# Retention of the per-pair running minima across trips of the hand-synchronised attention loop in a fused GNN + tree-FFN kernel

A Trainium2 kernel in raw Bass, reviewed for correctness before it was run.

## The reference

~~~python
import numpy as np
import jax
import jax.numpy as jnp
def _softmax(x, axis=-1):
    return jax.nn.softmax(x, axis=axis)
def _gelu(x):
    return jax.nn.gelu(x, approximate=True)
def _silu(x):
    return jax.nn.silu(x)
def _sigmoid(x):
    return jax.nn.sigmoid(x)
def _layernorm(x, axis=-1, eps=1e-05):
    m = jnp.mean(x, axis=axis, keepdims=True)
    v = jnp.var(x, axis=axis, keepdims=True)
    return (x - m) / jnp.sqrt(v + eps)
def _scatter_add(tgt, idx, src, axis=0):
    return tgt.at[idx].add(src)
def _segment_sum(src, seg, n):
    return jax.ops.segment_sum(src, seg, n)
kernel_name = 'mk_adj_ffn_d1_adj_r2_9a0968'
def setup_inputs(seed: int=0):
    np.random.seed(seed)
    _w = jnp.asarray
    def _rec_inputs():
        import jax
        import jax.numpy as jnp
        _gk = jax.random.key(seed)
        x = -0.001547 + 1.001 * jax.random.normal(jax.random.fold_in(_gk, 1), (512, 128), jnp.float32)
        _w = (1.0 + jnp.arange(512, dtype=jnp.float32)) ** (-0.5)
        _w = _w / _w.mean()
        _pij = jnp.clip(0.03125 * _w[:, None] * _w[None, :], 0.0, 1.0)
        _a = jax.random.uniform(jax.random.fold_in(_gk, 2), (512, 512)) < _pij
        adj = _a.astype(jnp.int32)
        return (x, adj)
    x, adj = _rec_inputs()
    def _L0_gnn_setup():
        import jax, jax.numpy as jnp
        import numpy as np
        BT, BN, D, H = (512, 512, 128, 8)
        DH = D // H
        key = jax.random.key(seed)
        ks = jax.random.split(key, 16)
        s = 1.0 / np.sqrt(D)
        return {'h_target': jax.random.normal(ks[0], (BT, D), jnp.float32), 'h_neigh': jax.random.normal(ks[1], (BN, D), jnp.float32), 'adjacency': jax.random.randint(ks[2], (BT, BN), 0, 2, jnp.int32), 'edge_types': jax.random.randint(ks[3], (BT, BN), 0, 2, jnp.int32), 'Wq': jax.random.normal(ks[4], (D, D), jnp.float32) * s, 'bq': jnp.zeros((D,), jnp.float32), 'Wk': jax.random.normal(ks[5], (D, D), jnp.float32) * s, 'bk': jnp.zeros((D,), jnp.float32), 'Wv': jax.random.normal(ks[6], (D, D), jnp.float32) * s, 'bv': jnp.zeros((D,), jnp.float32), 'Wo': jax.random.normal(ks[7], (D, D), jnp.float32) * s, 'bo': jnp.zeros((D,), jnp.float32), 'E': jax.random.normal(ks[8], (2, D), jnp.float32)}
    _L0_gnn_all = _L0_gnn_setup()
    _L0_gnn_in = {k: v for k, v in _L0_gnn_all.items() if k in ('h_neigh', 'Wq', 'bq', 'Wk', 'bk', 'Wv', 'bv', 'Wo', 'bo', 'E')}
    del _L0_gnn_all
    def _L0_ffn_setup():
        import jax, jax.numpy as jnp
        import numpy as np
        INPUT_WIDTH = 128
        DEPTH = 7
        OUTPUT_WIDTH = 128
        N_NODES = 2 ** (DEPTH + 1) - 1
        key = jax.random.key(seed)
        k_x, k_w1, k_w2 = jax.random.split(key, 3)
        init1 = 1.0 / np.sqrt(INPUT_WIDTH)
        x = jax.random.normal(k_x, (2, 512, INPUT_WIDTH), dtype=jnp.float32)
        w1s = jax.random.uniform(k_w1, (N_NODES, INPUT_WIDTH), jnp.float32, -init1, init1)
        b1s = jnp.zeros((N_NODES,), jnp.float32)
        w2s = jax.random.uniform(k_w2, (N_NODES, INPUT_WIDTH, OUTPUT_WIDTH), jnp.float32, -init1, init1)
        b2s = jnp.zeros((N_NODES, OUTPUT_WIDTH), jnp.float32)
        return {'x': x, 'w1s': w1s, 'b1s': b1s, 'w2s': w2s, 'b2s': b2s}
    _L0_ffn_all = _L0_ffn_setup()
    _L0_ffn_in = {k: v for k, v in _L0_ffn_all.items() if k in ('w1s', 'b1s', 'w2s', 'b2s')}
    del _L0_ffn_all
    return {'x': x, 'adj': adj, 'L0_gnn_h_neigh': _L0_gnn_in['h_neigh'], 'L0_gnn_Wq': _L0_gnn_in['Wq'], 'L0_gnn_bq': _L0_gnn_in['bq'], 'L0_gnn_Wk': _L0_gnn_in['Wk'], 'L0_gnn_bk': _L0_gnn_in['bk'], 'L0_gnn_Wv': _L0_gnn_in['Wv'], 'L0_gnn_bv': _L0_gnn_in['bv'], 'L0_gnn_Wo': _L0_gnn_in['Wo'], 'L0_gnn_bo': _L0_gnn_in['bo'], 'L0_gnn_E': _L0_gnn_in['E'], 'L0_ffn_w1s': _L0_ffn_in['w1s'], 'L0_ffn_b1s': _L0_ffn_in['b1s'], 'L0_ffn_w2s': _L0_ffn_in['w2s'], 'L0_ffn_b2s': _L0_ffn_in['b2s']}
def reference(x, adj, L0_gnn_h_neigh, L0_gnn_Wq, L0_gnn_bq, L0_gnn_Wk, L0_gnn_bk, L0_gnn_Wv, L0_gnn_bv, L0_gnn_Wo, L0_gnn_bo, L0_gnn_E, L0_ffn_w1s, L0_ffn_b1s, L0_ffn_w2s, L0_ffn_b2s):
    import jax
    import jax.numpy as jnp
    def _L0_gnn_ref(h_target, h_neigh, adjacency, edge_types, Wq, bq, Wk, bk, Wv, bv, Wo, bo, E):
        import jax, jax.numpy as jnp
        import numpy as np
        BT, BN, D, H = (512, 512, 128, 8)
        DH = D // H
        Bt, d = h_target.shape
        Bn = h_neigh.shape[0]
        msg = h_neigh[None, :, :] + E[edge_types]
        q = (h_target @ Wq.T + bq).reshape(Bt, H, DH)
        k = (msg @ Wk.T + bk).reshape(Bt, Bn, H, DH)
        v = (msg @ Wv.T + bv).reshape(Bt, Bn, H, DH)
        scores = jnp.einsum('bhd,bnhd->bhn', q, k) / np.sqrt(DH).astype(np.float32)
        mask = adjacency[:, None, :] == 0
        scores = jnp.where(mask, jnp.float32(-1000000000.0), scores)
        attn = jax.nn.softmax(scores, axis=-1)
        attn = jnp.where(mask, jnp.float32(0.0), attn)
        out = jnp.einsum('bhn,bnhd->bhd', attn, v).reshape(Bt, d)
        return out @ Wo.T + bo
    def _L0_ffn_ref(x, w1s, b1s, w2s, b2s):
        import jax, jax.numpy as jnp
        import numpy as np
        INPUT_WIDTH = 128
        DEPTH = 7
        OUTPUT_WIDTH = 128
        N_NODES = 2 ** (DEPTH + 1) - 1
        B, S, D = x.shape
        flat_x = x.reshape(B * S, D)
        T = flat_x.shape[0]
        current = jnp.zeros((T,), dtype=jnp.int32)
        all_nodes = []
        all_logits = []
        for _ in range(DEPTH + 1):
            all_nodes.append(current)
            score = jnp.einsum('td,td->t', flat_x, w1s[current]) + b1s[current]
            all_logits.append(score)
            choice = ((jnp.sign(score) + 1.0) / 2.0).astype(jnp.int32)
            current = current * 2 + choice + 1
        logits = jnp.stack(all_logits, axis=1)
        path_weights = jax.nn.gelu(jnp.abs(logits), approximate=False)
        out = jnp.zeros((T, OUTPUT_WIDTH), dtype=x.dtype)
        for i in range(DEPTH + 1):
            nodes_i = all_nodes[i]
            t_i = jnp.einsum('td,tdo->to', flat_x, w2s[nodes_i]) + b2s[nodes_i]
            out = out + t_i * path_weights[:, i][:, None]
        return out.reshape(B, S, OUTPUT_WIDTH)
    x = x + _L0_gnn_ref(_layernorm(x, axis=-1), L0_gnn_h_neigh, adj, adj, L0_gnn_Wq, L0_gnn_bq, L0_gnn_Wk, L0_gnn_bk, L0_gnn_Wv, L0_gnn_bv, L0_gnn_Wo, L0_gnn_bo, L0_gnn_E)
    x = x + _L0_ffn_ref(_layernorm(x, axis=-1)[None], L0_ffn_w1s, L0_ffn_b1s, L0_ffn_w2s, L0_ffn_b2s)[0]
    return x
_drawn_inputs = setup_inputs
def setup_inputs(seed=0):
    import zlib
    import numpy as np
    out = dict(_drawn_inputs(seed))
    spreads = {'L0_gnn_bq': (0.0, 0.1),
     'L0_gnn_bk': (0.0, 0.1),
     'L0_gnn_bv': (0.0, 0.1),
     'L0_gnn_bo': (0.0, 0.1),
     'L0_ffn_b1s': (0.0, 0.1),
     'L0_ffn_b2s': (0.0, 0.1)}
    factors = {}
    for name, (base, spread) in spreads.items():
        noise = np.random.default_rng([zlib.crc32(name.encode()), seed]).standard_normal(out[name].shape)
        drawn = base * np.exp(spread * noise) if base else spread * noise
        out[name] = jnp.asarray(drawn.astype(out[name].dtype))
    for name, factor in factors.items():
        out[name] = (out[name] * factor).astype(out[name].dtype)
    return out
~~~

## The kernel before

This version failed with a data race:

~~~text
RaceCondition: Single-core race (core 0)
WRITE(negmax_cur) without proper synchronization with prior op READ(negmax_cur) which is DVE instruction #64, but this WRITE is only synchronized with DVE instructions through #63.
Prior Instruction I-1055 : DVE TensorCopy out=[dt.float32@negmax_set:R[DVE_tmp_1060][[32, 128], [1, 16]]] in=[dt.float32@negmax_cur_set:[[16, 128], [1, 16]]]  update:S[max_kept]++1
Current Instruction I-926 : DVE TENSOR_TENSOR_REDUCE_ADD_MIN out=[dt.float32@prob_set:[[2048, 128], [1, 512]], dt.float32@negmax_cur_set:[[16, 128], [1, 1]]] in=[dt.float32@s_ps_set:[[2048, 128], [1, 512]], dt.float32@mask_set:[[1024, 128], [1, 512]], 300000000000000000000000000000000000000, 1] isa_opcode=174 verify=True op_name=TENSOR_TENSOR_REDUCE_ADD_MIN rd1_en=True subdim=0 shape=CustomDveShape.TTSS imm2=0.0 row=1 perf_max=0 stateful=False 
~~~

~~~python
from contextlib import ExitStack
import concourse.bass as bass
from concourse import mybir
F32 = mybir.dt.float32
I32 = mybir.dt.int32
ALU = mybir.AluOpType
ACT = mybir.ActivationFunctionType
P = 128
N_TOK = 512
N_NEIGH = 512
D = 128
HEADS = 8
DH = D // HEADS
TILES = N_TOK // P
NT = N_NEIGH // P
DEPTH = 7
LEVELS = DEPTH + 1
NODES = 2 ** LEVELS - 1
NODES_PAD = 2 ** LEVELS
QUAD = 32
GROUP = P // QUAD
GROUPS = HEADS // GROUP
EPS = 1e-5
MASKED = 1e9
SCALE = float(DH) ** -0.5
RING = 4
DVE_HEADS = (0, 2, 4, 6, 7)
ACT_HEADS = (1, 3, 5)
PAIR = 2
UNITS = PAIR * HEADS
W2_PARTS = 4
NPG = 4
NODE_GROUPS = NODES_PAD // NPG
def nth(t, unit):
    return UNITS * (t + 1) + unit + 1
def wait_moved(eng, moved_dve, moved_act, t, unit):
    turn, unit = (t, unit) if unit >= 0 else (t - 1, unit + UNITS)
    tile, h = divmod(unit, HEADS)
    sem, mine = (moved_dve, DVE_HEADS) if h in DVE_HEADS else (moved_act, ACT_HEADS)
    eng.wait_ge(sem, PAIR * len(mine) * (turn + 1) + len(mine) * tile + mine.index(h) + 1)
def gnn_ffn_kernel(nc, x, adj, neigh_t, w_t, bq, bk, bv, bo, edge, w1_t, b1, w2_t, b2, out):
    with ExitStack() as ctx:
        def sb(name, shape, dt=F32):
            return ctx.enter_context(nc.sbuf_tensor(name, shape, dt))
        def ps(name):
            return ctx.enter_context(nc.psum_tensor(name, [P, 512], F32))
        def sem(name):
            return ctx.enter_context(nc.semaphore(name))
        w2 = sb("w2", [P, NODES_PAD, D])
        x_sb = sb("x_sb", [P, TILES, D])
        adj_sb = sb("adj_sb", [P, TILES, N_NEIGH], I32)
        mask_all = adj_sb[:].bitcast(F32)
        mask = sb("mask", [P, PAIR, N_NEIGH])
        neigh = sb("neigh", [P, N_NEIGH])
        msg = sb("msg", [P, N_NEIGH])
        w_sb = sb("w_sb", [P, 4, D])
        w_pad = sb("w_pad", [P, 2, GROUPS * P])
        rows = sb("rows", [6, P])
        cols = sb("cols", [P, 6])
        vrow = sb("vrow", [1, 4 * 256])
        w1_sb = sb("w1_sb", [P, NODES_PAD])
        b2_sb = sb("b2_sb", [P, 2, D])
        ident = sb("ident", [P, P])
        ones = sb("ones", [1, P])
        mhalf = sb("mhalf", [P, TILES])
        stats = sb("stats", [P, TILES, 6])
        mv = sb("mv", [P, TILES, 2])
        veps = sb("veps", [P, TILES])
        rstd = sb("rstd", [P, TILES])
        h_sb = sb("h_sb", [P, TILES, D])
        h_t = sb("h_t", [P, N_TOK])
        q_t = sb("q_t", [P, GROUPS, N_TOK])
        k_t = sb("k_t", [P, GROUPS, N_NEIGH])
        q_cur = sb("q_cur", [P, PAIR, GROUPS, P])
        v_sb = sb("v_sb", [P, NT, D])
        prob = sb("prob", [P, RING, N_NEIGH])
        prob_t = sb("prob_t", [P, 2, NT, P])
        negmax_cur = sb("negmax_cur", [P, PAIR, HEADS])
        negmax = sb("negmax", [P, TILES, HEADS])
        psums = sb("psums", [P, TILES, HEADS])
        live = sb("live", [P, TILES, HEADS])
        o_sb = sb("o_sb", [P, TILES, D])
        o_t = sb("o_t", [P, N_TOK])
        x1 = sb("x1", [P, TILES, D])
        right = sb("right", [P, TILES, NODES_PAD])
        path = sb("path", [P, TILES, NODES_PAD])
        coef = sb("coef", [P, TILES, NODES_PAD])
        coef_t = prob[:, 0:2, :]
        s_ps = ctx.enter_context(nc.psum_tensor("s_ps", [P, GROUP, 512], F32))
        turn_ps = [ps(f"turn_ps{i}") for i in range(2)]
        o_ps = ps("o_ps")
        misc_ps = ps("misc_ps")
        x_in, adj_in, w_in, neigh_in = sem("x_in"), sem("adj_in"), sem("w_in"), sem("neigh_in")
        bias_in, w1_in = sem("bias_in"), sem("w1_in")
        w2_in = [sem(f"w2_in{i}") for i in range(W2_PARTS)]
        rows_zero, consts, mask_ready, vstep, wpad_ready = (
            sem("rows_zero"), sem("consts"), sem("mask_ready"), sem("vstep"), sem("wpad_ready"))
        veps_ready, rstd_ready, h_ready = sem("veps_ready"), sem("rstd_ready"), sem("h_ready")
        pe_setup, dve_setup = sem("pe_setup"), sem("dve_setup")
        q_copied, scored, masked, exped, turned, moved_dve, moved_act, summed = (
            sem("q_copied"), sem("scored"), sem("masked"), sem("exped"), sem("turned"),
            sem("moved_dve"), sem("moved_act"), sem("summed"))
        pe_tail, dve_tail, act_tail = sem("pe_tail"), sem("dve_tail"), sem("act_tail")
        max_kept, mask_built = sem("max_kept"), sem("mask_built")
        noded, weighed = sem("noded"), sem("weighed")
        final, stored = sem("final"), sem("stored")
        block = ctx.enter_context(nc.Block())
        @block.sync
        def _(sp):
            sp.dma_start(x_sb[:], x.rearrange("(t p) d -> p t d", p=P)).then_inc(x_in, 16)
            sp.dma_start(neigh[:], neigh_t).then_inc(neigh_in, 16)
            sp.dma_start(adj_sb[:], adj.rearrange("(t p) n -> p t n", p=P)).then_inc(adj_in, 16)
            sp.dma_start(w1_sb[:, 0:NODES], w1_t).then_inc(w1_in, 16)
            per = NODES_PAD // W2_PARTS
            for i in range(W2_PARTS):
                n0, n1 = i * per, min((i + 1) * per, NODES)
                sp.dma_start(w2[:, n0:n1, :], w2_t[:, n0 * D:n1 * D].rearrange("p (n o) -> p n o", o=D)
                             ).then_inc(w2_in[i], 16)
            sp.wait_ge(final, 1)
            sp.dma_start(out.rearrange("(t p) d -> p t d", p=P), x1[:]).then_inc(stored, 16)
            sp.wait_ge(stored, 16)
        @block.gpsimd
        def _(pool):
            nc.gpsimd.memset(rows[:], 0.0).then_inc(rows_zero, 1)
            nc.gpsimd.memset(b2_sb[:], 0.0).then_inc(rows_zero, 1)
            nc.gpsimd.memset(ident[:], 0.0).then_inc(consts, 1)
            pool.wait_ge(consts, 1)
            nc.gpsimd.affine_select(out=ident[:], in_=ident[:], compare_op=ALU.not_equal, fill=1.0,
                                    base=0, pattern=[[-1, P]], channel_multiplier=1).then_inc(consts, 1)
            nc.gpsimd.memset(ones[:], 1.0).then_inc(consts, 1)
            nc.gpsimd.memset(mhalf[:], -0.5).then_inc(consts, 1)
            nc.gpsimd.memset(w_pad[:], 0.0).then_inc(wpad_ready, 1)
            pool.wait_ge(wpad_ready, 1)
            pool.wait_ge(w_in, 16)
            for i in range(2):
                nc.gpsimd.tensor_copy(w_pad[:, i, :].rearrange("p (h c) -> p h c", c=QUAD)[:, :, 0:DH],
                                      w_sb[:, i, :].rearrange("p (h c) -> p h c", c=DH)
                                      ).then_inc(wpad_ready, 1)
            pool.wait_ge(veps_ready, 1)
            nc.gpsimd.tensor_tensor(rstd[:], veps[:], mhalf[:], ALU.pow).then_inc(rstd_ready, 1)
            nc.gpsimd.memset(w2[:, NODES:NODES_PAD, :], 0.0).then_inc(consts, 1)
            nc.gpsimd.memset(coef[:, :, NODES:NODES_PAD], 0.0).then_inc(consts, 1)
            nc.gpsimd.memset(path[:, :, 0:1], 1.0).then_inc(consts, 1)
            pool.wait_ge(adj_in, 16)
            nc.gpsimd.tensor_scalar(mask_all[:], adj_sb[:], 0.0, MASKED, ALU.is_equal, ALU.mult
                                    ).then_inc(mask_built, 1)
            pool.wait_ge(mask_built, 1)
            pool.wait_ge(dve_setup, 6)
            with pool.Fori(0, TILES // PAIR) as t:
                for s in range(PAIR):
                    pool.wait_ge(scored, nth(t, HEADS * (s + 1) - 1 - UNITS))
                    nc.gpsimd.tensor_copy(q_cur[:, s], q_t[:, :, bass.ds(t * (PAIR * P) + s * P, P)]
                                          ).then_inc(q_copied, 1)
                    pool.wait_ge(masked, nth(t, HEADS * (s + 1) - 1 - UNITS))
                    nc.gpsimd.tensor_copy(mask[:, s], mask_all[:, bass.ds(t * PAIR + s, 1), :
                                          ].rearrange("p a n -> p (a n)")).then_inc(mask_ready, 1)
            pool.wait_ge(veps_ready, 2)
            nc.gpsimd.tensor_tensor(rstd[:], veps[:], mhalf[:], ALU.pow).then_inc(rstd_ready, 1)
        @block.scalar
        def _(act):
            act.dma_start(w_sb[:], w_t.rearrange("p (m o) -> p m o", m=4)).then_inc(w_in, 16)
            act.dma_start(vrow[:, 0:D], bv.rearrange("(a n) -> a n", a=1)).then_inc(bias_in, 16)
            act.dma_start(vrow[:, D:2 * D], bo.rearrange("(a n) -> a n", a=1)).then_inc(bias_in, 16)
            act.dma_start(vrow[:, 2 * D:2 * D + NODES], b1.rearrange("(a n) -> a n", a=1)).then_inc(bias_in, 16)
            act.wait_ge(rows_zero, 2)
            act.dma_start(b2_sb[:, 0, :], b2[0:P, :]).then_inc(bias_in, 16)
            act.dma_start(b2_sb[0:NODES - P, 1, :], b2[P:NODES, :]).then_inc(bias_in, 16)
            for i, b in enumerate((bq, bk)):
                act.dma_start(rows[2 * i:2 * i + 2, :].rearrange("g (j c) -> g j c", c=QUAD)[:, :, 0:DH],
                              b.rearrange("(g j c) -> g j c", g=GROUPS, c=DH)).then_inc(bias_in, 16)
            act.dma_start(rows[4:6, :], edge).then_inc(bias_in, 16)
            act.preload_act_table(ACT.Exp)
            with act.Fori(0, TILES // PAIR) as t:
                for u in range(UNITS):
                    s, h = divmod(u, HEADS)
                    act.wait_ge(masked, nth(t, u))
                    nc.scalar.activation(prob[:, u % RING, :], prob[:, u % RING, :], ACT.Exp,
                                         bias=negmax_cur[:, s, h:h + 1], scale=-1.0,
                                         accum_out=psums[:, bass.ds(t * PAIR + s, 1), h:h + 1
                                                         ].rearrange("p a b -> p (a b)")).then_inc(exped, 1)
                    if (u - 1) % HEADS in ACT_HEADS and u >= 1:
                        act.wait_ge(turned, nth(t, u - 1))
                        act.wait_ge(summed, nth(t, u - 3))
                        nc.scalar.activation(prob_t[:, (u - 1) % 2].rearrange("p m t -> p (m t)"),
                                             turn_ps[(u - 1) % 2][:], ACT.Copy).then_inc(moved_act, 1)
            act.wait_ge(pe_tail, 5)
            nc.scalar.activation(coef[:, :, 0:NODES], s_ps[:, :, 0:NODES], ACT.Abs).then_inc(act_tail, 1)
            act.wait_ge(act_tail, 1)
            nc.scalar.activation(coef[:, :, 0:NODES], coef[:, :, 0:NODES], ACT.Gelu).then_inc(act_tail, 1)
        @block.tensor
        def _(pe):
            pe.wait_ge(consts, 4)
            pe.wait_ge(bias_in, 16 * 8)
            nc.tensor.transpose(misc_ps[:, 0:6], rows[:], ident[0:6, 0:6]).then_inc(pe_setup, 1)
            pe.wait_ge(h_ready, 1)
            for t in range(TILES):
                last = nc.tensor.transpose(turn_ps[0][:, t * P:(t + 1) * P], h_sb[:, t, :], ident[:])
            last.then_inc(pe_setup, 1)
            pe.wait_ge(wpad_ready, 3)
            pe.wait_ge(dve_setup, 2)
            for g in range(GROUPS):
                last = nc.tensor.matmul(s_ps[:, g, :], w_pad[:, 1, g * P:(g + 1) * P], msg[:],
                                        start=True, stop=True)
            last.then_inc(pe_setup, 1)
            for m in range(NT):
                nc.tensor.matmul(turn_ps[1][:, m * D:(m + 1) * D], msg[:, m * P:(m + 1) * P], w_sb[:, 2, :],
                                 start=True, stop=False)
                last = nc.tensor.matmul(turn_ps[1][:, m * D:(m + 1) * D], ones[:], vrow[:, 0:D],
                                        start=False, stop=True)
            last.then_inc(pe_setup, 1)
            pe.wait_ge(dve_setup, 3)
            for g in range(GROUPS):
                last = nc.tensor.matmul(s_ps[:, 2 + g, :], w_pad[:, 0, g * P:(g + 1) * P], h_t[:],
                                        start=True, stop=True)
            last.then_inc(pe_setup, 1)
            pe.wait_ge(dve_setup, 7)
            with pe.Fori(0, TILES // PAIR) as t:
                def scores(u):
                    s, h = divmod(u, HEADS)
                    g, j = divmod(h, GROUP)
                    lo = QUAD * j
                    if h == 0:
                        pe.wait_ge(q_copied, PAIR * t + s + 1)
                    pe.wait_ge(masked, nth(t, u - GROUP))
                    nc.tensor.matmul(s_ps[:, j, :], q_cur[lo:lo + DH, s, g, :], k_t[lo:lo + DH, g, :],
                                     start=True, stop=True).then_inc(scored, 1)
                def weighted_values(u):
                    s, h = divmod(u, HEADS)
                    wait_moved(pe, moved_dve, moved_act, t, u)
                    for m in range(NT):
                        last = nc.tensor.matmul(o_ps[:, bass.ds(t * (PAIR * D) + (s * D + h * DH), DH)],
                                                prob_t[:, u % 2, m, :],
                                                v_sb[:, m, h * DH:(h + 1) * DH],
                                                start=(m == 0), stop=(m == NT - 1))
                    last.then_inc(summed, 1)
                for u in range(GROUP):
                    scores(u)
                for u in range(UNITS):
                    pe.wait_ge(exped, nth(t, u))
                    wait_moved(pe, moved_dve, moved_act, t, u - 2)
                    for m in range(NT):
                        last = nc.tensor.transpose(turn_ps[u % 2][:, m * P:(m + 1) * P],
                                                   prob[:, u % RING, m * P:(m + 1) * P], ident[:])
                    last.then_inc(turned, 1)
                    if u + GROUP < UNITS:
                        scores(u + GROUP)
                    if u >= 1:
                        weighted_values(u - 1)
                weighted_values(UNITS - 1)
            pe.wait_ge(dve_tail, 3)
            for t in range(TILES):
                last = nc.tensor.transpose(turn_ps[0][:, t * P:(t + 1) * P], o_sb[:, t, :], ident[:])
            last.then_inc(pe_tail, 1)
            pe.wait_ge(dve_tail, 4)
            for t in range(TILES):
                nc.tensor.matmul(misc_ps[:, t * D:(t + 1) * D], o_t[:, t * P:(t + 1) * P], w_sb[:, 3, :],
                                 start=True, stop=False)
                last = nc.tensor.matmul(misc_ps[:, t * D:(t + 1) * D], ones[:], vrow[:, D:2 * D],
                                        start=False, stop=True)
            last.then_inc(pe_tail, 1)
            pe.wait_ge(h_ready, 2)
            for t in range(TILES):
                last = nc.tensor.transpose(turn_ps[1][:, t * P:(t + 1) * P], h_sb[:, t, :], ident[:])
            last.then_inc(pe_tail, 1)
            pe.wait_ge(dve_tail, 6)
            pe.wait_ge(w1_in, 16)
            for t in range(TILES):
                nc.tensor.matmul(s_ps[:, t, 0:NODES], h_t[:, t * P:(t + 1) * P], w1_sb[:, 0:NODES],
                                 start=True, stop=False)
                last = nc.tensor.matmul(s_ps[:, t, 0:NODES], ones[:], vrow[:, 2 * D:2 * D + NODES],
                                        start=False, stop=True)
                last.then_inc(pe_tail, 1) if t == 0 else None
            last.then_inc(pe_tail, 1)
            pe.wait_ge(dve_tail, 7)
            for c in range(2):
                for t in range(TILES):
                    last = nc.tensor.transpose(turn_ps[c][:, t * P:(t + 1) * P], coef[:, t, c * P:(c + 1) * P],
                                               ident[:])
            last.then_inc(pe_tail, 1)
            pe.wait_ge(dve_tail, 9)
            for t in range(TILES):
                for c in range(2):
                    last = nc.tensor.matmul(misc_ps[:, t * D:(t + 1) * D], coef_t[:, c, t * P:(t + 1) * P],
                                            b2_sb[:, c, :], start=(c == 0), stop=(c == 1))
            last.then_inc(pe_tail, 1)
            for i in range(W2_PARTS):
                pe.wait_ge(w2_in[i], 16)
            pe.wait_ge(consts, 7)
            with pe.Fori(0, NODE_GROUPS) as g:
                for t in range(TILES):
                    pe.wait_ge(weighed, NPG * TILES * g + t + 1)
                    nc.tensor.matmul(s_ps[:, t, :], h_t[:, t * P:(t + 1) * P],
                                     w2[:, bass.ds(g * NPG, NPG), :].rearrange("p n o -> p (n o)"),
                                     start=True, stop=True).then_inc(noded, 1)
        @block.vector
        def _(dve):
            steps = [0]
            def then(ins):
                steps[0] += 1
                ins.then_inc(vstep, 1)
                dve.wait_ge(vstep, steps[0])
            def normalise(src, nth):
                for t in range(TILES):
                    ins = nc.vector.bn_stats(stats[:, t, :], src[:, t, :])
                then(ins)
                for t in range(TILES):
                    ins = nc.vector.bn_aggr(mv[:, t, :], stats[:, t, :])
                then(ins)
                nc.vector.tensor_scalar(veps[:], mv[:, :, 1], EPS, None, ALU.add).then_inc(veps_ready, 1)
                dve.wait_ge(rstd_ready, nth)
                for t in range(TILES):
                    ins = nc.vector.tensor_scalar(h_sb[:, t, :], src[:, t, :], mv[:, t, 0:1],
                                                  rstd[:, t:t + 1], ALU.subtract, ALU.mult)
                ins.then_inc(h_ready, 1)
            for unit_sem in (scored, masked, exped, turned, summed):
                dve.sem_inc(unit_sem, UNITS)
            dve.sem_inc(moved_dve, PAIR * len(DVE_HEADS))
            dve.sem_inc(moved_act, PAIR * len(ACT_HEADS))
            dve.sem_inc(weighed, TILES)
            dve.wait_ge(x_in, 16)
            normalise(x_sb, 1)
            dve.wait_ge(pe_setup, 1)
            nc.vector.tensor_copy(cols[:], misc_ps[:, 0:6]).then_inc(dve_setup, 1)
            dve.wait_ge(dve_setup, 1)
            dve.wait_ge(neigh_in, 16)
            nc.vector.tensor_scalar(msg[:], neigh[:], cols[:, 5:6], None, ALU.add).then_inc(dve_setup, 1)
            dve.wait_ge(pe_setup, 2)
            nc.vector.tensor_copy(h_t[:], turn_ps[0][:]).then_inc(dve_setup, 1)
            dve.wait_ge(pe_setup, 3)
            for g in range(GROUPS):
                ins = nc.vector.tensor_scalar(k_t[:, g, :], s_ps[:, g, :], cols[:, 2 + g:3 + g], None, ALU.add)
            ins.then_inc(dve_setup, 1)
            dve.wait_ge(pe_setup, 4)
            nc.vector.tensor_copy(v_sb[:], turn_ps[1][:].rearrange("p (m d) -> p m d", d=D)).then_inc(dve_setup, 1)
            dve.wait_ge(pe_setup, 5)
            for g in range(GROUPS):
                ins = nc.vector.tensor_scalar(q_t[:, g, :], s_ps[:, 2 + g, :], cols[:, g:g + 1], -SCALE,
                                              ALU.add, ALU.mult)
            ins.then_inc(dve_setup, 2)
            with dve.Fori(0, TILES // PAIR) as t:
                for u in range(UNITS + 1):
                    s, h = divmod(u, HEADS)
                    if u < UNITS:
                        if h == 0:
                            dve.wait_ge(mask_ready, PAIR * t + s + 1)
                        dve.wait_ge(scored, nth(t, u))
                        dve.wait_ge(turned, nth(t, u - RING))
                        dve.nop(nofuse=True)
                        nc.vector.tensor_tensor_reduce(out=prob[:, u % RING, :], in0=s_ps[:, h % GROUP, :],
                                                       in1=mask[:, s, :], scale=1.0, scalar=3.0e38,
                                                       op0=ALU.add, op1=ALU.min,
                                                       accum_out=negmax_cur[:, s, h:h + 1]).then_inc(masked, 1)
                    if u >= 1 and (u - 1) % HEADS in DVE_HEADS:
                        dve.wait_ge(turned, nth(t, u - 1))
                        dve.wait_ge(summed, nth(t, u - 3))
                        nc.vector.tensor_copy(prob_t[:, (u - 1) % 2].rearrange("p m t -> p (m t)"),
                                              turn_ps[(u - 1) % 2][:]).then_inc(moved_dve, 1)
                dve.wait_ge(masked, nth(t, UNITS - 1))
                nc.vector.tensor_copy(negmax[:, bass.ds(t * PAIR, PAIR), :], negmax_cur[:]).then_inc(max_kept, 1)
            dve.wait_ge(exped, UNITS + HEADS * TILES)
            dve.wait_ge(max_kept, TILES // PAIR)
            nc.vector.reciprocal(psums[:], psums[:]).then_inc(dve_tail, 1)
            nc.vector.tensor_scalar(live[:], negmax[:], 0.5 * MASKED, None, ALU.is_lt).then_inc(dve_tail, 1)
            dve.wait_ge(dve_tail, 2)
            then(nc.vector.tensor_tensor(live[:], live[:], psums[:], ALU.mult))
            dve.wait_ge(summed, UNITS + HEADS * TILES)
            nc.vector.tensor_tensor(o_sb[:].rearrange("p t (h c) -> p (t h) c", c=DH),
                                    o_ps[:].rearrange("p (h c) -> p h c", c=DH),
                                    live[:].rearrange("p t h -> p (t h)").unsqueeze(2).to_broadcast(
                                        [P, TILES * HEADS, DH]), ALU.mult).then_inc(dve_tail, 1)
            dve.wait_ge(pe_tail, 1)
            nc.vector.tensor_copy(o_t[:], turn_ps[0][:]).then_inc(dve_tail, 1)
            dve.wait_ge(pe_tail, 2)
            nc.vector.tensor_tensor(x1[:], x_sb[:], misc_ps[:].rearrange("p (t d) -> p t d", d=D), ALU.add
                                    ).then_inc(dve_tail, 1)
            dve.wait_ge(dve_tail, 5)
            normalise(x1, 2)
            dve.wait_ge(pe_tail, 3)
            nc.vector.tensor_copy(h_t[:], turn_ps[1][:]).then_inc(dve_tail, 1)
            dve.wait_ge(pe_tail, 5)
            dve.wait_ge(consts, 7)
            then(nc.vector.tensor_scalar(right[:, :, 0:NODES], s_ps[:, :, 0:NODES], 0.0, None, ALU.is_gt))
            for l in range(DEPTH):
                n, at = 2 ** l, 2 ** l - 1
                child = path[:, :, 2 * at + 1:2 * at + 1 + 2 * n].rearrange("p t (n c) -> p t n c", c=2)
                then(nc.vector.tensor_tensor(child[:, :, :, 1], path[:, :, at:at + n],
                                             right[:, :, at:at + n], ALU.mult))
                then(nc.vector.tensor_tensor(child[:, :, :, 0], path[:, :, at:at + n],
                                             child[:, :, :, 1], ALU.subtract))
            dve.wait_ge(act_tail, 2)
            nc.vector.tensor_tensor(coef[:, :, 0:NODES], coef[:, :, 0:NODES], path[:, :, 0:NODES], ALU.mult
                                    ).then_inc(dve_tail, 1)
            dve.wait_ge(pe_tail, 6)
            for c in range(2):
                nc.vector.tensor_copy(coef_t[:, c, :], turn_ps[c][:]).then_inc(dve_tail, 1)
            dve.wait_ge(pe_tail, 7)
            then(nc.vector.tensor_tensor(x1[:], x1[:], misc_ps[:].rearrange("p (t d) -> p t d", d=D), ALU.add))
            with dve.Fori(0, NODE_GROUPS) as g:
                for i in range(NPG):
                    for t in range(TILES):
                        if i == 0:
                            dve.wait_ge(noded, TILES * g + t + 1)
                        dve.wait_ge(weighed, NPG * TILES * g + TILES * i + t + 1)
                        nc.vector.scalar_tensor_tensor(out=x1[:, t, :], in0=s_ps[:, t, i * D:(i + 1) * D],
                                                       scalar=coef[:, t, bass.ds(g * NPG + i, 1)],
                                                       in1=x1[:, t, :], op0=ALU.mult, op1=ALU.add
                                                       ).then_inc(weighed, 1)
            dve.wait_ge(weighed, TILES * (NODES_PAD + 1))
            dve.sem_inc(final, 1)
_INS = ("x", "adj", "neigh_t", "w_t", "bq", "bk", "bv", "bo", "edge", "w1_t", "b1", "w2_t", "b2")
def kernel(**inputs):
    import numpy as np
    import concourse.bacc as bacc
    from concourse.bass_utils import run_bass_kernel_spmd as run
    g = {k: np.asarray(v) for k, v in inputs.items()}
    laid = {
        "x": g["x"],
        "adj": g["adj"],
        "neigh_t": g["L0_gnn_h_neigh"].T,
        "w_t": np.concatenate([g[f"L0_gnn_W{m}"].T for m in "qkvo"], axis=1),
        "bq": g["L0_gnn_bq"], "bk": g["L0_gnn_bk"], "bv": g["L0_gnn_bv"], "bo": g["L0_gnn_bo"],
        "edge": g["L0_gnn_E"],
        "w1_t": g["L0_ffn_w1s"].T,
        "b1": g["L0_ffn_b1s"],
        "w2_t": g["L0_ffn_w2s"].transpose(1, 0, 2).reshape(D, NODES * D),
        "b2": g["L0_ffn_b2s"],
    }
    nc = bacc.Bacc("TRN2", target_bir_lowering=False, num_devices=1)
    arrays, args = {}, []
    for name in _INS:
        a = np.ascontiguousarray(laid[name])
        arrays[f"in_{name}"] = a
        args.append(nc.dram_tensor(f"in_{name}", a.shape, mybir.dt.from_np(a.dtype), kind="ExternalInput").ap())
    args.append(nc.dram_tensor("out_x", (N_TOK, D), F32, kind="ExternalOutput").ap())
    gnn_ffn_kernel(nc, *args)
    result = run(nc, [arrays], core_ids=[0])
    return result.results[0]["out_x"]
~~~

## The change

The attention loop handles two token tiles per trip and keeps each head's row minimum in a small buffer, `negmax_cur`. At the end of a trip that buffer is copied into the full `negmax` table, which later decides which rows have any neighbour. The Vector engine now waits for its own copy to complete, through `max_kept`, before the next trip writes `negmax_cur` again. The rest of the pipeline is unchanged.

~~~diff
--- before.py
+++ after.py
@@ -356,8 +356,9 @@
                         nc.vector.tensor_copy(prob_t[:, (u - 1) % 2].rearrange("p m t -> p (m t)"),
                                               turn_ps[(u - 1) % 2][:]).then_inc(moved_dve, 1)
                 dve.wait_ge(masked, nth(t, UNITS - 1))
                 nc.vector.tensor_copy(negmax[:, bass.ds(t * PAIR, PAIR), :], negmax_cur[:]).then_inc(max_kept, 1)
+                dve.wait_ge(max_kept, t + 1)
             dve.wait_ge(exped, UNITS + HEADS * TILES)
             dve.wait_ge(max_kept, TILES // PAIR)
             nc.vector.reciprocal(psums[:], psums[:]).then_inc(dve_tail, 1)
             nc.vector.tensor_scalar(live[:], negmax[:], 0.5 * MASKED, None, ALU.is_lt).then_inc(dve_tail, 1)
~~~

## The check

The check is the build for the chip, then a run in the instruction-level simulator with its race detector on. The run must end, and the outputs must be finite and agree with the reference within bounds. The ways it can end:

A. it passes
B. a data race: two accesses to the same memory (SBUF, PSUM or DRAM) that nothing orders, a PSUM bank conflict among them
C. a semaphore race: a wait that different increments can meet, or an increment or clear that is not ordered with a wait and can change what the wait sees
D. deadlock or hang: instructions wait on each other for ever, whether the build finds the cycle, the simulator stops, or the run times out
E. NaN or inf turns up in an output or on the way
F. wrong values: finite, but they differ from the reference by more than the check allows
G. a read of memory that was never written or still holds another tile's data, or an access out of bounds
H. the build refuses the kernel: no space, an operand or instruction that the hardware rules do not allow, or a check of the builder such as low-precision accumulation
I. the chip stops the program with an error

## The review, before the run

**The reported hazard.** In trip 1, `tensor_tensor_reduce` writes `negmax_cur` while the previous trip's `tensor_copy(negmax[...], negmax_cur[:])` may still be reading it. Both run on the Vector engine, and for these two instructions the tool counts queue order as no synchronisation. The copy increments `max_kept` once per trip. The new `dve.wait_ge(max_kept, t + 1)` needs 1 after trip 0 and 2 after trip 1, and only this copy increments the semaphore. The copy itself waits only for `masked`, so the new wait closes no cycle. The register-valued wait has the same form as `PAIR * t + s + 1`, already in this loop.

**Other reader of `negmax_cur`.** ScalarE reads it as `bias`. The trip-1 write of unit 0 first waits for `turned` ≥ nth(1,-4) = 29. That covers trip-0 units 0 to 12, each transposed only after its `exped`. Unit u is covered the same way.

**Trip 1 buffers.**
- `s_ps`: PE unit 0 waits for `masked` ≥ 29, so unit 12, the last reader of bank 0, is done.
- `prob`: the `turned` wait at u-4 covers the ring of four.
- `turn_ps`: `wait_moved` for unit 14 of turn 0 needs `moved_dve` ≥ 10+5+3+1 = 19, which is the right count.
- `prob_t`: unit 0 waits for `summed` ≥ 31, so unit 14 has been consumed.
- `q_cur` and `mask`: Pool waits for 24 and then 32 on `scored` and `masked`. DVE and PE wait for `mask_ready` and `q_copied` at 3 and 4.
- DVE owns units 0,2,4,6,7,8,10,12,14,15 and ScalarE owns 1,3,5,9,11,13. Every unit is moved exactly once.

**Progress.** Trip 0 can finish without trip-1 work. Loop-end totals are `exped` = `summed` = 16+32 = 48, matching the waits.

**Tail counts.** `dve_tail` runs reciprocal 1, live 2, `o_sb` 3, `o_t` 4, `x1` 5, `h_t` 6, `coef` 7, `coef_t` 8 and 9. `pe_tail` runs 1, 2, 3, then 4 and 5 from the two increments on logits, then 6 and 7. All waits agree. `consts` reaches 7.

**Tail reuse.** The second `normalise` rewrites `stats`, `mv`, `rstd` and `h_sb` only after earlier readers are ordered through `then`, `rstd_ready` and `pe_setup`. `coef_t` aliases `prob`, after `exped` and `summed` are complete. Logits in `s_ps` are overwritten by the node loop only after `dve_tail` 9, which follows `act_tail` 2.

**Node loop.** PE waits for `weighed` ≥ 16g+t+1. That is exactly the last read of tile t in group g-1 (4+16(g-1)+12+t+1). The DVE self-wait 16g+4i+t+1 is the previous update of `x1[:, t]`. The final value is 4+1024 = 1028 = 4·257.

**Accumulation.** Each group in `o_ps` and `misc_ps` runs start to stop before the next group opens in that bank, so clearing the written-bits cannot lose a partial sum.

**Uninitialised data.** Pad column 255 of `coef` and `w2`, and the last `b2_sb` row, are zeroed. Unwritten columns of `right`, `path` and `w1_sb` are never read.

**Numerics.** The queries carry -SCALE, so the minimum is the negated maximum and `exp(-prob+min)` is safe. Fully masked rows sum at least 1 and are zeroed by `live`. `path` follows 2c+1 and 2c+2, with zero scores going left as in the reference. `E[1]` alone suffices, because entries with adjacency 0 are masked.

**Least trusted place.** After `pe_tail` 5, ScalarE's `Abs` and DVE's `is_gt` both read `s_ps[:, :, 0:NODES]`, and nothing orders them. The Trainium skill's PSUM page says simultaneous reads by two engines in one bank and quadrant raise a collision on hardware. No bytes conflict, so a detector based on reads and writes accepts this; one that models bank reads would not. The earlier failure stopped before this code, so it gives no evidence here.

Chances: A 72%, B 15%, C 2%, D 3%, E 1%, F 4%, G 1%, H 1%, I 1%.

Forecast: A

## The result

The version failed with a data race.

~~~text
PsumBankConflict: PSUM bank conflict (core 0): DVE READ(s_ps) and the earlier Activation READ(s_ps) both use PSUM bank 0, partitions 0-31, and nothing orders them: the earlier instruction is Activation instruction #54 and engine DVE is only synchronized with Activation instructions through #53. Two engines may not access one 2048-byte PSUM bank within the same 32-partition quadrant at the same time, reads included and whether or not their bytes overlap (here partitions 0-127 on Activation and 0-127 on DVE): the bank is one single-ported RAM per partition and the hardware does not arbitrate. On trn2 the NEFF runs to completion and NRT reports TRAINIUM_NC_ERROR_TYPE_PSUM_COLLISION (NRT_EXEC_COMPLETED_WITH_ERR, code 1004), a colliding read can return corrupted data and a colliding Activation or DVE write is mostly dropped; measured for every pairing of a PE write, an Activation read or write and a DVE read or write in one block, clean across quadrants and across banks. Order the two with a semaphore wait, or put them on different banks. (neuron-cc's scheduler fences such pairs, in a pass concourse does not run; Tile serializes the accesses to each PSUM bank.)
Prior Instruction I-346 : ACT Activation wait:S[pe_tail]>=5 out=[dt.float32@coef_set:[[1024, 128], [256, 4], [1, 255]]] in=[dt.float32@s_ps_set:[[2048, 128], [512, 4], [1, 255]], 0, 1, 0] func=ActivationFunctionType.Abs  update:S[act_tail]++1
Current Instruction I-1099 : DVE TensorScalarPtr wait:S[consts]>=7 out=[dt.float32@right_set:[[1024, 128], [256, 4], [1, 255]]] in=[dt.float32@s_ps_set:[[2048, 128], [512, 4], [1, 255]], 0] op0=AluOpType.is_gt reverse0=False op1=AluOpType.bypass reverse1=False apply_transpose=False is_tensor_scalar_addr=False is_scalar_tensor_tensor=False is_tensor_tensor_scan=False negate_second_output=False  update:S[vstep]++1
~~~

## The repair

A later version passed the same check. Against the failing version:

~~~diff
--- before.py
+++ after.py
@@ -101,6 +101,7 @@
             sem("q_copied"), sem("scored"), sem("masked"), sem("exped"), sem("turned"),
             sem("moved_dve"), sem("moved_act"), sem("summed"))
         pe_tail, dve_tail, act_tail = sem("pe_tail"), sem("dve_tail"), sem("act_tail")
+        right_ready = sem("right_ready")
         max_kept, mask_built = sem("max_kept"), sem("mask_built")
         noded, weighed = sem("noded"), sem("weighed")
         final, stored = sem("final"), sem("stored")
@@ -183,7 +184,7 @@
                         act.wait_ge(summed, nth(t, u - 3))
                         nc.scalar.activation(prob_t[:, (u - 1) % 2].rearrange("p m t -> p (m t)"),
                                              turn_ps[(u - 1) % 2][:], ACT.Copy).then_inc(moved_act, 1)
-            act.wait_ge(pe_tail, 5)
+            act.wait_ge(right_ready, 1)
             nc.scalar.activation(coef[:, :, 0:NODES], s_ps[:, :, 0:NODES], ACT.Abs).then_inc(act_tail, 1)
             act.wait_ge(act_tail, 1)
             nc.scalar.activation(coef[:, :, 0:NODES], coef[:, :, 0:NODES], ACT.Gelu).then_inc(act_tail, 1)
@@ -380,7 +381,9 @@
             nc.vector.tensor_copy(h_t[:], turn_ps[1][:]).then_inc(dve_tail, 1)
             dve.wait_ge(pe_tail, 5)
             dve.wait_ge(consts, 7)
-            then(nc.vector.tensor_scalar(right[:, :, 0:NODES], s_ps[:, :, 0:NODES], 0.0, None, ALU.is_gt))
+            nc.vector.tensor_scalar(right[:, :, 0:NODES], s_ps[:, :, 0:NODES], 0.0, None, ALU.is_gt
+                                    ).then_inc(right_ready, 1)
+            dve.wait_ge(right_ready, 1)
             for l in range(DEPTH):
                 n, at = 2 ** l, 2 ** l - 1
                 child = path[:, :, 2 * at + 1:2 * at + 1 + 2 * n].rearrange("p t (n c) -> p t n c", c=2)
~~~

## Which parts matter

Each of these was run through the same check:

- only the part of the repair at lines 104 to 104 (from `max_kept, mask_built = sem("max_kept"), sem("mask_built")`) of the failing version: failed with a data race, as before
- the repair without its part at lines 186 to 186 (from `act.wait_ge(pe_tail, 5)`) of the failing version: failed with a data race, as before
- the repair without its part at lines 383 to 383 (from `then(nc.vector.tensor_scalar(right[:, :, 0:NODES], s_ps[:, :, 0:NODES]`) of the failing version: deadlocked ("DeadlockException: Deadlock detected! / simulate(): machine quiescent with 47 timeline(s) still parked — deadlock: /   core 0 I-1130: parked on SemWait { wait: SyncWait { sync_type: semaphore, id: 130, ant_name: Some("act_tail"), wait_mode: sem_ge_imm, wait_value: Some(2), wait_reg: None }, receive_overhead_ns: 7 }")

## Why

**The fault.** Two engines read the same PSUM banks in the tail of the kernel, and no wait connects the two reads.

On ScalarE the lines are `act.wait_ge(pe_tail, 5)` and then the `ACT.Abs` activation, which reads `s_ps[:, :, 0:NODES]`. On the Vector engine they are `dve.wait_ge(pe_tail, 5)`, `dve.wait_ge(consts, 7)` and then the `ALU.is_gt` instruction, which reads the same slice.

`s_ps` has shape `[P, GROUP, 512]` in F32. Each of its four blocks is 512 × 4 = 2048 bytes per partition, one bank. Each instruction reads 255 elements in every one of the four banks, on all 128 partitions.

**How the message comes about.**
- The last matmul of the logits raises `pe_tail` to 5. That one increment releases both engines.
- ScalarE starts `Abs`. It increments `act_tail`, but the Vector engine first looks at `act_tail` at `dve.wait_ge(act_tail, 2)`, after the whole `path` loop.
- The Vector engine's other condition, `consts`, comes from Pool and says nothing about ScalarE. The printed waits show this: `wait:S[pe_tail]>=5` on one side, `wait:S[consts]>=7` on the other.
- In the other direction, `is_gt` increments `vstep`, and ScalarE never waits on `vstep`.

So the Vector engine is ordered with ScalarE only up to the instruction before `Abs`, and the detector reports bank 0, partitions 0-31. Both accesses are reads. The rule is about the bank's single port, so matching or disjoint bytes make no difference.

**The change under review.** The added `dve.wait_ge(max_kept, t + 1)` has nothing to do with this fault. The run now stops at the tail and no longer names `negmax_cur`. The `Abs` and `is_gt` lines are the same in both versions; the earlier run had stopped on `negmax_cur`.

**The repair.** Two parts do the work and need each other.
- `is_gt` now carries `.then_inc(right_ready, 1)`, so the increment fires when that instruction completes.
- ScalarE waits on `act.wait_ge(right_ready, 1)` before `Abs`. Dropping `pe_tail` there loses nothing, because `is_gt` itself runs only after `pe_tail` 5.

The declaration of `right_ready` alone failed as before. Leaving out the ScalarE wait also failed as before.

Leaving out the Vector part deadlocked. In code order ScalarE reaches `act.wait_ge(right_ready, 1)` ahead of `Abs` and `Gelu`, the only two instructions that raise `act_tail`. The Vector engine runs `is_gt` and the `path` steps, then comes to `dve.wait_ge(act_tail, 2)`. It waits for ScalarE, and ScalarE waits for an increment that no instruction makes. The message prints the `act_tail` wait; ScalarE's position follows from the code.

The line `dve.wait_ge(right_ready, 1)` replaces the self-wait that `then` supplied and keeps the `path` steps behind the write of `right`. It was not run apart from the increment beside it.

This is a cure: the two reads can no longer overlap. The cost is that `Abs` starts after `is_gt`.

**Not settled.** The opposite order, with the Vector engine waiting for `Abs` through `act_tail`, was not run. Nor was a ScalarE wait on the existing `vstep` in place of a new semaphore.

## On a chip

Yes, it can do harm: the Trainium skill's PSUM page reports that a ScalarE read beside a Vector read in one bank and quadrant raised the collision error (status 1004) on every execute tried with the two streams overlapping, and that colliding readers mostly got wrong data. Here that could corrupt the logits' magnitudes in `coef` or the branch choices in `right`. One increment releases both reads, so overlap is likely, but this kernel was not run on a chip.

## The review in hindsight

The review named the cause and chose another letter. It wrote that `Abs` and `is_gt` "both read `s_ps[:, :, 0:NODES]`, and nothing orders them", and it cited the rule that reads of one bank collide.

It wrote "a detector based on reads and writes accepts this; one that models bank reads would not", and both halves hold. The step that went wrong is the weighing: putting A at 72% favoured, without evidence, a detector that compares bytes only, although letter B of the check names a PSUM bank conflict. The earlier `negmax_cur` message showed how one byte conflict is reported and said nothing about how PSUM banks are treated. With a confirmed unordered pair in one bank and quadrant, and a page that includes reads against reads, the rule itself was the better guide, and B deserved far more than 15%.

The code settled the ordering before any run. Both engines wait on `pe_tail` at 5, ScalarE never waits on `vstep`, and the Vector engine waits on `act_tail` only after the `path` loop.

The review's remark that the earlier failure "stopped before this code, so it gives no evidence here" was correct. Its account of the `max_kept` wait also held: that race did not return.

## What to carry to other kernels

For each PSUM bank, list every engine that touches it, reads included, and require a semaphore path between any two engines on the same bank and 32-partition quadrant. A producer increment that releases consumers on two engines does not order those consumers with each other; if they share a bank and quadrant and no other wait orders them, one needs a wait on the other's completion. When a run stops at one race, check the code after that point as if it had never been run. Add the increment and its wait together, since in the runs above the wait alone deadlocked.
